# A change to a kernel

A Trainium2 kernel in Tile for eight cores. Each change is traced through the code before it is run; then its result is given, and at the end why.

## The inputs

From the reference program:

~~~python
kernel_name = 'mk_macaron_d1_jaxref_r4_f77b80'
~~~

The reference program's inputs, by name, type and shape, before any split over the cores:

~~~text
L0_attn_x: bfloat16 [2, 4096, 256]
L0_attn_Wq: bfloat16 [256, 256]
L0_attn_bq: bfloat16 [256]
L0_attn_Wk: bfloat16 [256, 256]
L0_attn_bk: bfloat16 [256]
L0_attn_Wv: bfloat16 [256, 256]
L0_attn_bv: bfloat16 [256]
L0_attn_Wo: bfloat16 [256, 256]
L0_attn_bo: bfloat16 [256]
L0_ffn_mix_kernel: bfloat16 [3, 256]
L0_ffn_W1: bfloat16 [9, 256, 64]
L0_ffn_b1: bfloat16 [9, 64]
L0_ffn_W2: bfloat16 [9, 64, 256]
L0_ffn_b2: bfloat16 [9, 256]
L0_ffn_Wo1: bfloat16 [256, 64]
L0_ffn_bo1: bfloat16 [64]
L0_ffn_Wo2: bfloat16 [64, 9]
L0_ffn_bo2: bfloat16 [9]
L0_ffn_gamma: bfloat16 [256]
L0_ffn_beta: bfloat16 [256]
~~~

## The kernel

This version passes the check below. Lines that stand in the diff are not repeated here, as marked.

~~~python
import concourse.bass as bass
from concourse import mybir
from concourse.libnrt import PhysicalAddress, get_dma_mask_from_physical, logical_to_physical_core_id
BF = mybir.dt.bfloat16
F32 = mybir.dt.float32
F16 = mybir.dt.float16
I32 = mybir.dt.int32
ACT = mybir.ActivationFunctionType
OP = mybir.AluOpType
AX = mybir.AxisListType
EPS = 1e-5
LCOL = 256 + 257
def input_shard_spec():
    return {}
def _peer(arm, dst_rank):
    lg = arm.logical
    return logical_to_physical_core_id(lg - lg % 8 + dst_rank, 0, trn_type="TRN2")
def _masks(arm, ranks, n=4):
    taken = 0
    res = []
    for rk in ranks:
        pd = _peer(arm, rk)
        free = get_dma_mask_from_physical(arm.pa.phys, pd) & ~taken
        m = [e for e in range(16) if free >> e & 1][:n]
        assert len(m) == n, (rk, m)
        mask = sum(1 << e for e in m)
        taken |= mask
        res.append((mask, PhysicalAddress.from_phys(pd)))
    return res
def kernel(tc, ins, outs):
    nc = tc.nc
    with tc.sbuf_pool(name="cst", bufs=1) as cst, \
            tc.sbuf_pool(name="wk", bufs=4) as wk, \
            tc.sbuf_pool(name="pp", bufs=4) as ppool, \
            tc.psum_pool(name="ps", bufs=4) as psw, \
            tc.psum_pool(name="po", bufs=1) as pso:
        _body(tc, nc, ins, outs[0], cst, wk, ppool, psw, pso)
def _merge(items):
    import heapq
    q = []
    for n, (start, gen) in enumerate(items):
        heapq.heappush(q, (start, n, gen))
    while q:
        t, n, gen = heapq.heappop(q)
        try:
            d = next(gen)
        except StopIteration:
            continue
        heapq.heappush(q, (t + (1.0 if d is None else d), n, gen))
def _drain(gen):
    for _ in gen:
        pass
def _body(tc, nc, ins, out, cst, wk, ppool, psw, pso):
    x = ins["L0_attn_x"]
    V, S, G, T = nc.vector, nc.scalar, nc.gpsimd, nc.tensor
# ... lines 56 to 61 stand in the diff
    pid = nc.partition_id()
    b = (pid >> 2).with_bounds(min_val=0, max_val=1)
    r = (pid & 3).with_bounds(min_val=0, max_val=3)
    xsb = ct([128, 8, 256], BF, "xsb")
    xv = x[:, :, :].rearrange("b (j r p) d -> p b j r d", r=4, p=128)
    hx = ct([16, 256], BF, "hx")
    xc = x[:, :, :].rearrange("b (c q) d -> (b c) q d", q=512)
    def load_x(lo, hi):
        D.dma_start(out=xsb[:, lo:hi, :], in_=xv[:, bass.ds(b, 1), lo:hi, bass.ds(r, 1), :])
    kmb = ct([128, 3, 2], BF, "kmb")
    w1 = ct([128, 2, 640], BF, "w1")
    wo2b = ct([65, 9], BF, "wo2b")
    bo1b = ct([64, 1], BF, "bo1b")
    w2 = ct([128, 5, 256], BF, "w2")
    b1b = ct([128, 5], BF, "b1b")
    b2b = ct([9, 256], BF, "b2b")
    gb = ct([128, 2, 256], BF, "gb")
    bob = ct([128, 256], BF, "bob")
    wq = ct([128, 2, 256], BF, "wq")
    wkx = ct([128, 2, 257], BF, "wkx")
    bqb = ct([128, 2], BF, "bqb")
    wv = ct([128, 2, 256], BF, "wv")
    wo = ct([128, 2, 256], BF, "wo")
    bvb = ct([128, 2], BF, "bvb")
    A = nc.scalar
    W1 = ins["L0_ffn_W1"]
    W2 = ins["L0_ffn_W2"]
    B1i = ins["L0_ffn_b1"]
    bc = lambda t: t.rearrange("(o d) -> o d", o=1).broadcast_to([128, 256])
    A.dma_start(out=kmb[:], in_=ins["L0_ffn_mix_kernel"].rearrange("t (h f) -> f t h", h=2))
    load_x(0, 2)
    A.dma_start(out=w1[:, :, 512:576], in_=ins["L0_ffn_Wo1"].rearrange("(h f) m -> f h m", h=2))
    A.dma_start(out=w1[:, :, 576:640], in_=W1[8].rearrange("(h f) m -> f h m", h=2))
    for h in range(2):
        A.dma_start(out=w1[:, h, 0:512].rearrange("f (p m) -> f p m", p=8), in_=W1[0:8, h * 128:(h + 1) * 128, :].rearrange("p f m -> f p m"))
    ql = ((r * 128 + 511) & 511).with_bounds(min_val=0, max_val=511)
    qr = ((r * 128 + 128) & 511).with_bounds(min_val=0, max_val=511)
    c0 = b * 8
# ... lines 100 to 157 stand in the diff
    bh = ct([128, 256], F32, "bh")
    xT = ct([128, 2, 8, 130], F16, "xT")
# ... lines 160 to 167 stand in the diff
    rla = ct([128, 8], F32, "rla")
    rall = ct([128, 8, 8], F32, "rall")
    stair = ct([128, 896], BF, "stair")
    msk = ct([128, 4, 128], BF, "msk")
    eall = ct([128, 8, 32], F16, "eall")
    mine = [ct([128, LCOL], BF, f"mine{i}") for i in range(8)]
    every = [ct([128, 4, LCOL], BF, f"every{i}") for i in range(8)]
    qT = [ct([128, 2, 128], BF, f"qT{i}") for i in range(8)]
    osb = [ct([128, 256], BF, f"osb{i}") for i in range(8)]
# ... lines 177 to 201 stand in the diff
            st = wk.tile([128, 6], F32, name=name + "st", tag="st", bufs=16)
            V.bn_stats(st[:parts], s)
# ... lines 204 to 243 stand in the diff
        pm = pt([128, 2, 128], F32, "pm")
# ... lines 245 to 268 stand in the diff
        V.scalar_tensor_tensor(eq[:], sc, mx[:, 0:1], ramp[:], op0=OP.is_equal, op1=OP.mult)
# ... lines 270 to 294 stand in the diff
    cq = ct([128, 2], F32, "cq")
# ... lines 296 to 355 stand in the diff
        for d in range(2):
            for k in range(2):
# ... lines 358 to 363 stand in the diff
        V.tensor_tensor(cq[:], cq[:], pq[:, 3:5], op=OP.subtract)
    def kslice(kt, h):
        return every[kt // 4][:, kt % 4, h * 128:(h + 1) * 128]
    def vslice(kt):
        return every[kt // 4][:, kt % 4, 256:513]
    ov = out[:, :, :].rearrange("b (j r p) d -> b p r j d", r=4, p=128)
    with tc.collective(replica_groups=[list(range(8))],
                       shared_outs=[hL[:], hR[:], rall[:], eall[:]] + [e[:] for e in every] + [o[:] for o in orx + orx2], sems=27) as cc:
# ... lines 372 to 398 stand in the diff
                rank = arm.logical % 8
                base = rank - rank % 4
                tr = []
                for mask, pa in _masks(arm, [base + i for i in range(4)]):
# ... lines 403 to 447 stand in the diff
                (mr, par_), (ml, pal) = _masks(arm, [base + (rr + 1) % 4, base + (rr + 3) % 4])
                lo = j + (1 if rr == 3 else 0)
                ro = j + (0 if rr == 0 else 1)
# ... lines 451 to 463 stand in the diff
                D.dma_start(out=ov[bb, :, :, j, :], in_=rx[:, 4 * bb:4 * bb + 4, :])
        waited = set()
        def ffn2(j):
            for k in (j, j + 1):
                if k < 8 and k not in waited:
                    waited.add(k)
# ... lines 470 to 509 stand in the diff
        V.tensor_scalar(ok[:], rall[:].rearrange("p r j -> p (r j)"), 1e-30, None, op0=OP.is_gt)
        V.tensor_reduce(okm[:], ok[:], axis=AX.X, op=OP.min)
        pf = pt([1, 1], F32, "pf")
        T.matmul(pf[:], lhsT=okm[:], rhs=onb[:, 0:1], start=True, stop=True)
        fl = ct([1, 1], I32, "fl")
# ... lines 515 to 524 stand in the diff
            cc.remote_dma_broadcast_einops(eall[:], ed2[:].rearrange("p e s h -> p (e s h)"), remote_sem=e2sem, repeat="R p f -> S p R f")
            cc.wait_inc(e2sem, 16, acquire=[eall[:]])
            ev = eall[:].rearrange("p r (e s h) -> p r e s h", e=2, s=8)
            for e, off in ((1, 3), (0, 1)):
                pd = ct([128, 10, 2], F16, f"pad{e}")
                V.memset(pd[:], 0.0)
                nb = (b * 4 + ((r + off) & 3)).with_bounds(min_val=0, max_val=7)
                V.tensor_copy(pd[:, 1:9, :], ev[:, bass.ds(nb, 1), e, :, :].rearrange("p r s h -> p (r s) h"))
                st = ((r + 3) >> 2).with_bounds(min_val=0, max_val=1) if e else (1 + ((r + 1) >> 2)).with_bounds(min_val=1, max_val=2)
                V.tensor_copy(xT2[:, :, :, 0 if e else 129], pd[:, bass.ds(st, 8), :].rearrange("p s h -> p h s"))
            for j in range(8):
                _drain(ffn_b(j, xT2, 3, x2[:, j, :], osb[j][:]))
                cc.remote_dma_broadcast_einops(orx2[j][:], osb[j][:], remote_sem=o2sem, repeat="R p f -> S p R f")
            cc.wait_inc(o2sem, 128, acquire=[o[:] for o in orx2])
# ... lines 539 to 545 stand in the diff
        T.transpose(p[:, kt, :], msk[:, kt, :], idb[:])
    V.tensor_copy(mq[:], p[:])
    def scores(j, u):
        s = pt([128, 512], F32, "s")
        for n in range(4):
            for h in range(2):
                T.matmul(s[:, n * 128:(n + 1) * 128], lhsT=qT[j][:, h, :], rhs=kslice(4 * u + n, h), start=h == 0, stop=h == 1)
        a = ppool.tile([128, 512], F32, name="a", tag="a")
        V.tensor_scalar(a[:].bitcast(I32), s[:].bitcast(I32), 0x7FFFFFFF, None, op0=OP.bitwise_and)
        if u == j:
            V.tensor_tensor(a[:], a[:], mq[:].rearrange("p k q -> p (k q)"), op=OP.mult)
        return a
    for j in range(8):
        nm = wk.tile([128, 9], F32, name="nm", tag="nm")
        for u in range(j + 1):
            a = scores(j, u)
            V.tensor_reduce(nm[:, u:u + 1], a[:], axis=AX.X, op=OP.max)
        V.tensor_reduce(nm[:, 8:9], nm[:, 0:j + 1], axis=AX.X, op=OP.max)
        V.tensor_scalar(nm[:, 8:9], nm[:, 8:9], -1.0, None, op0=OP.mult)
        O = pso.tile([128, 257], F32, name="O", tag="O")
        for u in range(j + 1):
            a = scores(j, u)
            P = ppool.tile([128, 512], BF, name="P", tag="P")
            S.activation(P[:], a[:], ACT.Exp, bias=nm[:, 8:9])
            if u == j:
                V.tensor_tensor(P[:], P[:], mq[:].rearrange("p k q -> p (k q)"), op=OP.mult)
            pp = pt([128, 4, 128], BF, "pp")
            for n in range(4):
                T.transpose(pp[:, n, :], P[:, n * 128:(n + 1) * 128], idb[:])
            PT = ppool.tile([128, 4, 128], BF, name="PT", tag="PT", bufs=2)
            V.tensor_copy(PT[:], pp[:])
            for n in range(4):
                T.matmul(O[:], lhsT=PT[:, n, :], rhs=vslice(4 * u + n), start=u == 0 and n == 0, stop=u == j and n == 3)
        rl = wk.tile([128, 1], F32, name="rl", tag="rl")
        V.reciprocal(rl[:], O[:, 256:257])
        V.scalar_tensor_tensor(x2[:, j, :], O[:, 0:256], rl[:], x1[:, j, :], op0=OP.mult, op1=OP.add)
~~~

## The check

Each version is built for the chip and then run in the instruction-level simulator with its race detector on. The run must end, and the outputs must be finite and agree with the reference within bounds. A version can fail by a data race, a semaphore race, a deadlock, NaN or inf, wrong values, a read of memory that it has not written, or a refusal by the build. The simulator fills memory that was never written with NaN and refuses most reads of bytes that still belong to an earlier tile. Tile gives a tile its slot at its first write; tiles of one tag take their slots in the order in which the code first writes them, while other ready work may be reordered; a deadlock over slots is found when the kernel is built.

## Change 1, to the kernel above

~~~diff
--- before.py
+++ after.py
@@ -56,6 +56,8 @@
     D = nc.sync
     def ct(shape, dt, name):
         return cst.tile(shape, dt, name=name)
+    sched = tc.manual_schedule(engines={mybir.EngineType.Pool, mybir.EngineType.DVE, mybir.EngineType.PE, mybir.EngineType.Activation})
+    sched.__enter__()
     warm = ct([1, 1], F32, "warm")
     V.memset(warm[:], 0.0)
     S.activation(warm[:], warm[:], ACT.Tanh)
@@ -100,58 +102,52 @@
     cl = (c0 + ((r + 3) >> 2)).with_bounds(min_val=0, max_val=9)
     cr = (c0 + ((r + 1) >> 2)).with_bounds(min_val=0, max_val=9)
     D.dma_start(out=hx[1:8, :], in_=xc[bass.ds(cl, 7), bass.ds(ql, 1), :])
+    D.dma_start(out=hx[0:1, :], in_=xc[bass.ds(c0, 1), bass.ds(ql, 1), :])
     D.dma_start(out=hx[8:15, :], in_=xc[bass.ds(cr, 7), bass.ds(qr, 1), :])
-    D.dma_start(out=hx[0:1, :], in_=xc[bass.ds(c0, 1), bass.ds(ql, 1), :])
     D.dma_start(out=hx[15:16, :], in_=xc[bass.ds(c0 + 7, 1), bass.ds(qr, 1), :])
+    load_x(2, 8)
     D.dma_start(out=bo1b[:], in_=ins["L0_ffn_bo1"].rearrange("(m o) -> m o", o=1))
     D.dma_start(out=wo2b[0:64, :], in_=ins["L0_ffn_Wo2"][:, :])
     D.dma_start(out=wo2b[64:65, :], in_=ins["L0_ffn_bo2"].rearrange("(o p) -> o p", o=1))
-    load_x(2, 4)
     D.dma_start(out=w2[:, 0:4, :], in_=W2[0:8].rearrange("(c t) m d -> (t m) c d", t=2))
     D.dma_start(out=w2[64:128, 4, :], in_=W2[8])
-    load_x(4, 8)
     D.dma_start(out=b1b[0:64, 0:4], in_=B1i[0:8].rearrange("(c t) m -> t m c", t=2)[0])
     D.dma_start(out=b1b[64:128, 0:4], in_=B1i[0:8].rearrange("(c t) m -> t m c", t=2)[1])
     D.dma_start(out=b1b[64:128, 4:5], in_=B1i[8:9].rearrange("p m -> m p"))
     D.dma_start(out=b2b[:], in_=ins["L0_ffn_b2"][:, :])
     D.dma_start(out=gb[:, 0, :], in_=bc(ins["L0_ffn_gamma"]))
     D.dma_start(out=gb[:, 1, :], in_=bc(ins["L0_ffn_beta"]))
+    D.dma_start(out=wo[:], in_=ins["L0_attn_Wo"].rearrange("(h k) e -> k h e", h=2))
     D.dma_start(out=wv[:], in_=ins["L0_attn_Wv"].rearrange("(h k) e -> k h e", h=2))
-    D.dma_start(out=wo[:], in_=ins["L0_attn_Wo"].rearrange("(h k) e -> k h e", h=2))
+    D.dma_start(out=bvb[:], in_=ins["L0_attn_bv"].rearrange("(h k) -> k h", h=2))
+    D.dma_start(out=bob[:], in_=bc(ins["L0_attn_bo"]))
     D.dma_start(out=wq[:], in_=ins["L0_attn_Wq"].rearrange("(h k) e -> k h e", h=2))
     D.dma_start(out=wkx[:, :, 0:256], in_=ins["L0_attn_Wk"].rearrange("(h k) e -> k h e", h=2))
     D.dma_start(out=wkx[:, :, 256:257], in_=ins["L0_attn_bk"].rearrange("(h k o) -> k h o", h=2, o=1))
     D.dma_start(out=bqb[:], in_=ins["L0_attn_bq"].rearrange("(h k) -> k h", h=2))
-    D.dma_start(out=bvb[:], in_=ins["L0_attn_bv"].rearrange("(h k) -> k h", h=2))
-    D.dma_start(out=bob[:], in_=bc(ins["L0_attn_bo"]))
     onb = ct([128, 128], BF, "onb")
     V.memset(onb[:], 1.0)
     idb = ct([128, 128], BF, "idb")
     idh = ct([128, 128], F16, "idh")
     G.affine_select(out=idb[:], in_=onb[:], pattern=[[-1, 128]], compare_op=OP.is_equal, fill=0.0, base=0, channel_multiplier=1)
-    V.tensor_copy(idh[:], idb[:])
     mhalf = ct([128, 8], F32, "mhalf")
     V.memset(mhalf[:], -0.5)
     vt = ct([16, 4], F32, "vt")
     V.memset(vt[:], 1.0)
     G.affine_select(out=vt[:], in_=vt[:], pattern=[[100, 4]], compare_op=OP.not_equal, fill=0.0, base=0, channel_multiplier=1)
     G.affine_select(out=vt[:], in_=vt[:], pattern=[[100, 4]], compare_op=OP.not_equal, fill=0.0, base=-315, channel_multiplier=1)
-    valid = ct([16, 1], F32, "valid")
-    V.tensor_copy(valid[:], vt[:, bass.ds(r, 1)])
     ramp = ct([128, 9], F32, "ramp")
     for p in range(9):
         V.memset(ramp[:, p:p + 1], 9.0 - p)
-    kmf = ct([128, 6], F32, "kmf")
-    V.tensor_copy(kmf[:], kmb[:].rearrange("f t h -> f (t h)"))
-    dg = ct([128, 6, 128], BF, "dg")
-    for i in range(6):
-        V.tensor_scalar(dg[:, i, :], idb[:], kmf[:, i:i + 1], None, op0=OP.mult)
     t32 = [ct([128, 128], F32, f"t32{i}") for i in range(4)]
     hkb = [ct([128, 640], BF, f"hkb{i}") for i in range(4)]
     for i in range(4):
-        V.memset(t32[i][64:128, :], 0.0)
-        V.memset(t32[i][64:65, :], 1.0)
+        G.memset(t32[i][64:128, :], 1.0)
         V.memset(hkb[i][:, 512:576], 0.0)
+    V.tensor_copy(idh[:], idb[:])
+    valid = ct([16, 1], F32, "valid")
+    kmf = ct([128, 6], F32, "kmf")
+    dg = ct([128, 6, 128], BF, "dg")
     wo2 = ct([128, 9], F32, "wo2")
     bo1 = ct([64, 1], F32, "bo1")
     gh = ct([128, 256], BF, "gh")
@@ -160,8 +156,6 @@
     xT2 = ct([128, 2, 8, 130], F16, "xT2")
     hL = ct([128, 9, 2], F16, "hL")
     hR = ct([128, 9, 2], F16, "hR")
-    V.memset(hL[:], 0.0)
-    V.memset(hR[:], 0.0)
     edge = [ct([128, 2, 2], F16, f"edge{g}") for g in range(8)]
     x1 = ct([128, 8, 256], F32, "x1")
     x2 = ct([128, 8, 256], F32, "x2")
@@ -177,25 +171,34 @@
     orx = [ct([128, 8, 256], BF, f"orx{i}") for i in range(8)]
     orx2 = [nc.dram_tensor(f"orx2_{i}", [128, 8, 256], BF) for i in range(8)]
     crowR = ct([128, 256], BF, "crowR")
-    def consts2():
-        V.memset(w2[0:64, 4, :], 0.0)
-        V.memset(crowR[:], 0.0)
-        for g in range(8):
-            V.memset(mine[g][:, 512:513], 1.0)
-        V.memset(wo2[:], 0.0)
+    V.memset(hL[:], 0.0)
+    V.memset(hR[:], 0.0)
+    V.memset(wo2[:], 0.0)
+    V.memset(w2[0:64, 4, :], 0.0)
+    V.memset(crowR[:], 0.0)
+    for g in range(8):
+        V.memset(mine[g][:, 512:513], 1.0)
+    B1 = ct([128, 45], BF, "B1")
+    V.memset(B1[:], 0.0)
+    onf = ct([128, 128], F32, "onf")
+    nob = ct([128, 128], BF, "nob")
+    V.memset(onf[:], 1.0)
+    V.memset(nob[:], -1.0)
+    V.tensor_copy(kmf[:], kmb[:].rearrange("f t h -> f (t h)"))
+    for i in range(6):
+        V.tensor_scalar(dg[:, i, :], idb[:], kmf[:, i:i + 1], None, op0=OP.mult)
     def consts2b():
+        V.tensor_copy(bo1[:], bo1b[:])
         V.tensor_copy(wo2[0:65, :], wo2b[:])
-        V.tensor_copy(bo1[:], bo1b[:])
-        V.tensor_scalar(bh[:], gb[:, 1, :], 0.5, None, op0=OP.mult)
-        V.tensor_scalar(gh[:], gb[:, 0, :], 0.5, None, op0=OP.mult)
+        yield
     def consts3():
-        V.memset(stair[:], 1.0)
-        G.affine_select(out=stair[:], in_=stair[:], pattern=[[1, 896]], compare_op=OP.is_ge, fill=0.0, base=-384, channel_multiplier=-1)
+        G.affine_select(out=stair[:].rearrange("p (a c) -> p a c", c=128), in_=onb[:].unsqueeze(1).broadcast_to([128, 7, 128]), pattern=[[128, 7], [1, 128]], compare_op=OP.is_ge, fill=0.0, base=-384, channel_multiplier=-1)
         for kt in range(4):
+            yield 2.0
             G.tensor_copy(msk[:, kt, :], stair[:, bass.ds((r + (3 - kt)) * 128, 128)])
     def pt(shape, dt=F32, name="w"):
-        return psw.tile(shape, dt, name=name, tag="w")
-    def ln_stats(srcs, parts, name, plus=0.0):
+        return psw.tile(shape, dt, name=name, tag="w", bufs=3)
+    def ln_stats(srcs, parts, name, plus=0.0, after=0.75):
         n = len(srcs)
         mv = wk.tile([128, n, 2], F32, name=name + "mv", tag="mv", bufs=16)
         for i, s in enumerate(srcs):
@@ -204,40 +207,48 @@
             V.bn_aggr(mv[:parts, i, :], st[:parts])
         rs = wk.tile([128, n], F32, name=name + "rs", tag="rs", bufs=16)
         V.tensor_scalar(rs[:parts], mv[:parts, :, 1], EPS, None, op0=OP.add)
+        yield 0.25 + 0.4 * n
         G.tensor_tensor(rs[:parts], rs[:parts], mhalf[:parts, :n], op=OP.pow)
         if plus is None:
             return rs, mv
+        yield 0.55 + 0.16 * n
         nb = wk.tile([128, n], F32, name=name + "nb", tag="nb", bufs=16)
         V.scalar_tensor_tensor(nb[:parts], mv[:parts, :, 0], -1.0, rs[:parts], op0=OP.mult, op1=OP.mult)
         if plus:
             V.tensor_scalar(nb[:parts], nb[:parts], plus, None, op0=OP.add)
         return rs, nb
     def halo1():
-        rs, nb = ln_stats([hx[:]], 16, "h")
-        xlh = wk.tile([16, 256], F16, name="xlh", tag="xlh")
+        rs, nb = yield from ln_stats([hx[:]], 16, "h")
+        xlh = wk.tile([16, 256], F16, name="xlh", tag="xlh", bufs=1)
+        V.tensor_copy(valid[:], vt[:, bass.ds(r, 1)])
         V.tensor_scalar(nb[:16], nb[:16], valid[:], None, op0=OP.mult)
         V.tensor_scalar(rs[:16], rs[:16], valid[:], None, op0=OP.mult)
-        G.tensor_scalar(xlh[:], hx[:], rs[:16, 0:1], nb[:16, 0:1], op0=OP.mult, op1=OP.add)
+        V.tensor_scalar(xlh[:], hx[:], rs[:16, 0:1], nb[:16, 0:1], op0=OP.mult, op1=OP.add)
+        yield 0.6
         ph = pt([128, 2, 16], F16, "ph")
         for h in range(2):
             T.transpose(ph[:, h, :], xlh[:, h * 128:(h + 1) * 128], idh[:16, :16])
+        yield 0.3
         V.tensor_copy(xT[:, :, :, 0], ph[:, :, 0:8])
         V.tensor_copy(xT[:, :, :, 129], ph[:, :, 8:16])
     xlns = {}
-    def ffn_a(j, src, which):
-        rs, nb = ln_stats([src], 128, f"a{which}")
-        yield 0.9
-        xln = wk.tile([128, 256], F16, name="xln", tag=f"xln{min(which, 2)}", bufs=8)
-        G.tensor_scalar(xln[:], src, rs[:, 0:1], nb[:, 0:1], op0=OP.mult, op1=OP.add)
-        xlns[which, j] = xln
+    def ffn_a(js, src, which):
+        rs, nb = yield from ln_stats([src(j) for j in js], 128, f"a{which}")
+        yield 0.25
+        for i, j in enumerate(js):
+            xln = wk.tile([128, 256], F16, name="xln", tag=f"xln{min(which, 2)}", bufs=8)
+            G.tensor_scalar(xln[:], src(j), rs[:, i:i + 1], nb[:, i:i + 1], op0=OP.mult, op1=OP.add)
+            xlns[which, j] = xln
+            yield 0.55
     def ffn_t(j, xTt, which):
         xln = xlns[which, j]
         p = pt([128, 2, 128], F16, "ptr")
         for h in range(2):
             T.transpose(p[:, h, :], xln[:, h * 128:(h + 1) * 128], idh[:])
-        S.copy(xTt[:, :, j, 1:129], p[:])
+        yield 0.35
         if which >= 2:
             V.tensor_copy(edge[j][:].rearrange("p e h -> p h e"), p[:, :, 0:128:127])
+        S.copy(xTt[:, :, j, 1:129], p[:])
     def ffn_b(j, xTt, which, src, dst):
         par = j % 4
         xln = xlns[which, j]
@@ -245,24 +256,26 @@
         for h in range(2):
             for t in range(3):
                 T.matmul(pm[:, h, :], lhsT=dg[:, t * 2 + h, :], rhs=xTt[:, h, j, t:t + 128], start=t == 0, stop=t == 2)
+        yield 0.65
         xm = wk.tile([128, 2, 128], F16, name="xm", tag="xm")
         S.copy(xm[:], pm[:])
-        yield 1.2
-        p4 = pt([128, 512], F32, "p4")
+        yield 0.5
+        pz = pt([128, 128], F32, "pz")
         for h in range(2):
-            T.matmul(p4[:, 0:128], lhsT=w1[:, h, 512:640], rhs=xm[:, h, :], start=h == 0, stop=h == 1)
-        S.activation(t32[par][0:64, :], p4[0:64, 0:128], ACT.Tanh, bias=bo1[:])
-        yield 0.9
-        xb = wk.tile([128, 256], F32, name="xb", tag="xb")
-        G.tensor_tensor(xb[:], src, bh[:], op=OP.add)
-        sc = p4[:, 128:137]
+            T.matmul(pz[:], lhsT=w1[:, h, 512:640], rhs=xm[:, h, :], start=h == 0, stop=h == 1)
+        yield 0.4
+        S.activation(t32[par][0:64, :], pz[0:64, :], ACT.Tanh, bias=bo1[:])
+        yield 0.5
+        hb = psw.tile([128, 128], F32, name="hb", tag="hb", bufs=1)
+        sc = hb[:, 0:9]
         T.matmul(sc, lhsT=t32[par][:], rhs=wo2[:], start=True, stop=True)
-        p8 = p4[:, 144:208]
+        p8 = hb[:, 16:80]
         for h in range(2):
             T.matmul(p8, lhsT=xm[:, h, :], rhs=w1[:, h, 576:640], start=h == 0, stop=h == 1)
-        hp = psw.tile([128, 512], F32, name="hp", tag="s", bufs=3)
+        hp = psw.tile([128, 512], F32, name="hp", tag="s", bufs=2)
         for h in range(2):
             T.matmul(hp[:], lhsT=xm[:, h, :], rhs=w1[:, h, 0:512], start=h == 0, stop=h == 1)
+        yield 0.35
         mx = wk.tile([128, 2], F32, name="mx", tag="mx")
         eq = wk.tile([128, 9], F32, name="eq", tag="eq")
         V.tensor_reduce(mx[:, 0:1], sc, axis=AX.X, op=OP.max)
@@ -270,25 +283,29 @@
         V.tensor_reduce(mx[:, 1:2], eq[:], axis=AX.X, op=OP.max)
         hk = hkb[par]
         V.tensor_scalar(hk[:, 512:521], eq[:], mx[:, 1:2], None, op0=OP.is_equal)
-        yield 1.0
+        yield 0.9
         V.tensor_tensor(hk[:, 0:512].rearrange("p (c m) -> p c m", c=8), hp[:].rearrange("p (c m) -> p c m", c=8),
                         hk[:, 512:520].unsqueeze(2).broadcast_to([128, 8, 64]), op=OP.mult)
         V.tensor_tensor(hk[:, 576:640], p8, hk[:, 520:521].broadcast_to([128, 64]), op=OP.mult)
-        yield 1.0
+        yield 0.9
         hm = wk.tile([128, 5, 128], BF, name="hm", tag="hm")
         pk = pt([128, 5, 128], BF, "pk")
         for c in range(5):
             T.transpose(pk[:, c, :], hk[:, c * 128:(c + 1) * 128], idb[:])
+        yield 0.5
         S.copy(hm[:], pk[:])
-        yield 1.2
-        pc = pt([128, 256], F32, "pc")
+        xb = wk.tile([128, 256], F32, name="xb", tag="xb")
+        G.tensor_tensor(xb[:], src, bh[:], op=OP.add)
+        yield 0.8
+        pc = psw.tile([128, 256], F32, name="pc", tag="pc", bufs=1)
         T.matmul(pc[:], lhsT=idh[:], rhs=xln[:], start=True, stop=False)
         for c in range(5):
             T.matmul(pc[:], lhsT=hm[:, c, :], rhs=w2[:, c, :], start=False, stop=c == 4)
-        rs, mv = ln_stats([pc[:]], 128, f"b{which}", None)
+        yield 1.0
+        rs, mv = yield from ln_stats([pc[:]], 128, f"b{which}", None)
         t2 = wk.tile([128, 256], F32, name="t2", tag="t2")
         V.scalar_tensor_tensor(t2[:], pc[:], mv[:, 0, 0:1], gh[:], op0=OP.subtract, op1=OP.mult)
-        yield 2.2
+        yield 0.9
         V.scalar_tensor_tensor(dst, t2[:], rs[:, 0:1], xb[:], op0=OP.mult, op1=OP.add)
     Aw = ct([128, 2, 256], BF, "Aw")
     wvo = ct([128, 2, 256], BF, "wvo")
@@ -296,60 +313,65 @@
     cst_row = ct([128, 256], F32, "crow")
     def fold0():
         bsm = ct([9, 256], F32, "bsm")
-        B1 = ct([128, 45], BF, "B1")
-        V.memset(B1[:], 0.0)
         V.tensor_copy(B1[0:64, 0:44:11], b1b[0:64, 0:4])
         V.tensor_copy(B1[64:128, 1:45:11], b1b[64:128, 0:4])
         V.tensor_copy(B1[64:128, 44:45], b1b[64:128, 4:5])
+        V.tensor_copy(bsm[:], b2b[:])
+        yield 0.6
         pb = pt([9, 256], F32, "pb")
         for c in range(5):
             T.matmul(pb[:], lhsT=B1[:, c * 9:(c + 1) * 9], rhs=w2[:, c, :], start=c == 0, stop=c == 4)
-        V.tensor_copy(bsm[:], b2b[:])
+        yield 1.0
         V.tensor_tensor(w2[0:9, 4, :], pb[:], bsm[:], op=OP.add)
-        yield 0.0
-    def fold():
+    def fold0b():
+        V.tensor_scalar(bh[:], gb[:, 1, :], 0.5, None, op0=OP.mult)
+        V.tensor_scalar(gh[:], gb[:, 0, :], 0.5, None, op0=OP.mult)
+        yield
+    woT = ct([128, 2, 256], BF, "woT")
+    def fold1():
         pw = pt([128, 2, 2, 128], BF, "pw")
         for v in range(2):
             for d in range(2):
                 T.transpose(pw[:, v, d, :], wo[:, d, v * 128:(v + 1) * 128], idb[:])
-        woT = ct([128, 2, 256], BF, "woT")
+        yield 0.5
         S.copy(woT[:], pw[:].rearrange("p v d c -> p v (d c)"))
+        yield 0.7
         pv = pt([128, 2, 256], F32, "pv")
         for e in range(2):
             for v in range(2):
                 T.matmul(pv[:, e, :], lhsT=wv[:, v, e * 128:(e + 1) * 128], rhs=woT[:, v, :], start=v == 0, stop=v == 1)
+        yield 0.9
         S.copy(wvo[:], pv[:])
-        yield 1.0
-        nob = ct([128, 128], BF, "nob")
-        V.memset(nob[:], -1.0)
+        yield 0.7
         pr = pt([128, 256], F32, "pr")
         for v in range(2):
             T.matmul(pr[:], lhsT=bvb[:, v:v + 1].broadcast_to([128, 128]), rhs=woT[:, v, :], start=v == 0, stop=False)
         for e in range(2):
             T.matmul(pr[:], lhsT=nob[:], rhs=wvo[:, e, :], start=False, stop=e == 1)
+        yield 0.9
         V.tensor_tensor(cst_row[:], pr[:], bob[:], op=OP.add)
         hi = ct([128, 256], BF, "hi")
         V.tensor_copy(hi[:], cst_row[:])
         V.tensor_copy(crowR[0:1, :], hi[0:1, :])
         V.tensor_tensor(crowR[32:33, :], cst_row[32:33, :], hi[32:33, :], op=OP.subtract)
-        yield 1.0
+    def fold2():
         sA = ct([128, 2], F32, "sA")
+        rk = ct([128, 2], F32, "rk")
+        gk = ct([128, 2], F32, "gk")
         for e in range(2):
             pa = pt([128, 257], F32, "pa")
             for k in range(2):
                 T.matmul(pa[:], lhsT=wq[:, k, e * 128:(e + 1) * 128], rhs=wkx[:, k, :], start=k == 0, stop=k == 1)
+            yield 0.6
             V.tensor_reduce(sA[:, e:e + 1], pa[:, 0:256], axis=AX.X, op=OP.add)
             V.tensor_tensor(sA[:, e:e + 1], pa[:, 256:257], sA[:, e:e + 1], op=OP.subtract)
             V.tensor_scalar(sA[:, e:e + 1], sA[:, e:e + 1], 1.0 / 256, None, op0=OP.mult)
             V.tensor_scalar(Aw[:, e, :], pa[:, 0:256], sA[:, e:e + 1], 1.0 / 16, op0=OP.add, op1=OP.mult)
-        yield 1.0
-        rk = ct([128, 2], F32, "rk")
-        gk = ct([128, 2], F32, "gk")
-        onf = ct([128, 128], F32, "onf")
-        V.memset(onf[:], 1.0)
+            yield 0.6
         V.tensor_reduce(rk[:], wkx[:, :, 0:256], axis=AX.X, op=OP.add)
         V.tensor_tensor(rk[:], wkx[:, :, 256], rk[:], op=OP.subtract)
         V.tensor_tensor(gk[:], rk[:], bqb[:], op=OP.mult)
+        yield 1.2
         pq = pt([128, 8], F32, "pq")
         for k in range(2):
             T.matmul(pq[:, 0:1], lhsT=onf[:], rhs=gk[:, k:k + 1], start=k == 0, stop=k == 1)
@@ -358,6 +380,7 @@
                 T.matmul(pq[:, 1 + d:2 + d], lhsT=wkx[:, k, d * 128:(d + 1) * 128], rhs=bqb[:, k:k + 1], start=k == 0, stop=k == 1)
             for k in range(2):
                 T.matmul(pq[:, 3 + d:4 + d], lhsT=Aw[:, k, d * 128:(d + 1) * 128], rhs=onb[:, 0:1], start=k == 0, stop=k == 1)
+        yield 0.6
         g0 = ct([128, 1], F32, "g0")
         V.tensor_scalar(g0[:], pq[:, 0:1], 1.0 / 256, None, op0=OP.mult)
         V.tensor_scalar(cq[:], pq[:, 1:3], g0[:], 1.0 / 16, op0=OP.add, op1=OP.mult)
@@ -372,27 +395,30 @@
         kvsem, edsem, osem = cc.sems[0:8], cc.sems[8:16], cc.sems[16:24]
         fsem, e2sem, o2sem = cc.sems[24], cc.sems[25], cc.sems[26]
         def proj(j):
-            rs, nb = ln_stats([x1[:, j, :]], 128, "p", 1.0)
+            rs, nb = yield from ln_stats([x1[:, j, :]], 128, "p", 1.0)
+            yield 0.35
             y = wk.tile([128, 256], BF, name="y", tag="y")
-            S.activation(y[:], x1[:, j, :], ACT.Identity, bias=nb[:, 0:1], scale=rs[:, 0:1])
-            yield 2.0
+            G.tensor_scalar(y[:], x1[:, j, :], rs[:, 0:1], nb[:, 0:1], op0=OP.mult, op1=OP.add)
+            yield 0.75
             p = pt([128, 2, 128], BF, "pty")
             for h in range(2):
                 T.transpose(p[:, h, :], y[:, h * 128:(h + 1) * 128], idb[:])
             m = mine[j]
             yT = m[:, 0:256].rearrange("p (h t) -> p h t", h=2)
+            yield 0.35
             S.copy(m[:, 0:256], p[:].rearrange("p h t -> p (h t)"))
-            yield 0.7
+            yield 0.5
             pv = pt([128, 256], F32, "pvv")
             T.matmul(pv[:], lhsT=onb[:], rhs=crowR[:], start=True, stop=False)
             for e in range(2):
                 T.matmul(pv[:], lhsT=yT[:, e, :], rhs=wvo[:, e, :], start=False, stop=e == 1)
-            S.copy(m[:, 256:512], pv[:])
-            yield 0.3
             pq = pt([128, 2, 128], F32, "pqq")
             for d in range(2):
                 for e in range(2):
                     T.matmul(pq[:, d, :], lhsT=Aw[:, e, d * 128:(d + 1) * 128], rhs=yT[:, e, :], start=e == 0, stop=e == 1)
+            yield 0.55
+            S.copy(m[:, 256:512], pv[:])
+            for d in range(2):
                 S.activation(qT[j][:, d, :], pq[:, d, :], ACT.Identity, bias=cq[:, d:d + 1])
             yield 0.6
             for arm in tc.SwitchCoreId([mybir.EngineType.Pool], n=128):
@@ -403,45 +429,42 @@
                     tr.append(bass.RemoteDMATransfer(dma_engine_mask=mask, srcs=[m[:]], dsts=[bass.Dst(every[j][:, rank % 4, :], rid=pa.rid, pnc=pa.pnc, write_sem=kvsem[j].sem)], alu_op=bass.HOSTGEN_ALU_COPY))
                 cc.remote_dma_fused(tr)
         n_soft = [0]
-        def attn(j, pace):
-            cc.wait_inc(kvsem[j], 16, acquire=[every[j][:]], expected_ns=4000)
-            O = pso.tile([128, 257], F32, name="O", tag="O")
-            def soft(u):
-                s = psw.tile([128, 512], F32, name="s", tag="s", bufs=3)
-                for n in range(4):
-                    for h in range(2):
-                        T.matmul(s[:, n * 128:(n + 1) * 128], lhsT=kslice(4 * u + n, h), rhs=qT[j][:, h, :], start=h == 0, stop=h == 1)
-                a = ppool.tile([128, 512], F32, name="a", tag="a")
-                n_soft[0] += 1
-                if n_soft[0] % 4 == 3:
-                    S.activation(a[:], s[:], ACT.Abs)
-                else:
-                    V.tensor_scalar(a[:].bitcast(I32), s[:].bitcast(I32), 0x7FFFFFFF, None, op0=OP.bitwise_and)
-                P = ppool.tile([128, 512], BF, name="P", tag="P")
-                S.activation(P[:], a[:], ACT.Exp)
-                if u == j:
-                    V.tensor_tensor(P[:], P[:], msk[:].rearrange("p k q -> p (k q)"), op=OP.mult)
-                return P
-            def av(u, P):
-                for n in range(4):
-                    T.matmul(O[:], lhsT=P[:, n * 128:(n + 1) * 128], rhs=vslice(4 * u + n), start=u == 0 and n == 0, stop=u == j and n == 3)
-            order = [j] + list(range(j)) if False else list(range(j + 1))
-            pend = []
-            for u in order:
-                pend.append((u, soft(u)))
-                if len(pend) > 2:
-                    av(*pend.pop(0))
-                yield pace
-            while pend:
-                av(*pend.pop(0))
-                yield pace * 0.6
+        Os = {}
+        def unit(j, u, first, last):
+            if first:
+                cc.wait_inc(kvsem[j], 16, acquire=[every[j][:]], expected_ns=4000)
+                Os[j] = pso.tile([128, 257], F32, name="O", tag="O")
+            O = Os[j]
+            s = psw.tile([128, 512], F32, name="s", tag="s", bufs=2)
+            for n in range(4):
+                for h in range(2):
+                    T.matmul(s[:, n * 128:(n + 1) * 128], lhsT=kslice(4 * u + n, h), rhs=qT[j][:, h, :], start=h == 0, stop=h == 1)
+            yield 0.65
+            a = ppool.tile([128, 512], F32, name="a", tag="a")
+            n_soft[0] += 1
+            if n_soft[0] % 4 == 3:
+                S.activation(a[:], s[:], ACT.Abs)
+            else:
+                V.tensor_scalar(a[:].bitcast(I32), s[:].bitcast(I32), 0x7FFFFFFF, None, op0=OP.bitwise_and)
+            yield 0.75
+            P = ppool.tile([128, 512], BF, name="P", tag="P")
+            S.activation(P[:], a[:], ACT.Exp)
+            yield 0.6
+            if u == j:
+                V.tensor_tensor(P[:], P[:], msk[:].rearrange("p k q -> p (k q)"), op=OP.mult)
+                yield 0.45
+            for n in range(4):
+                T.matmul(O[:], lhsT=P[:, n * 128:(n + 1) * 128], rhs=vslice(4 * u + n), start=first and n == 0, stop=last and n == 3)
+            if last:
+                yield 0.7
+                yield from attn_end(j, O)
+        def attn_end(j, O):
             V.reciprocal(rla[:, j:j + 1], O[:, 256:257])
             V.scalar_tensor_tensor(x2[:, j, :], O[:, 0:256], rla[:, j:j + 1], x1[:, j, :], op0=OP.mult, op1=OP.add)
+            yield 0.5
+            yield from ffn_a([j], lambda j: x2[:, j, :], 2)
+            yield from ffn_t(j, xT2, 2)
             yield 0.4
-            yield from ffn_a(j, x2[:, j, :], 2)
-            yield 0.8
-            ffn_t(j, xT2, 2)
-            yield 0.8
             for arm in tc.SwitchCoreId([mybir.EngineType.Pool], n=128):
                 rank = arm.logical % 8
                 base, rr = rank - rank % 4, rank % 4
@@ -451,13 +474,13 @@
                 cc.remote_dma_fused([
                     bass.RemoteDMATransfer(dma_engine_mask=mr, srcs=[edge[j][:, 1]], dsts=[bass.Dst(hL[:, lo, :], rid=par_.rid, pnc=par_.pnc, write_sem=edsem[j].sem)], alu_op=bass.HOSTGEN_ALU_COPY),
                     bass.RemoteDMATransfer(dma_engine_mask=ml, srcs=[edge[j][:, 0]], dsts=[bass.Dst(hR[:, ro, :], rid=pal.rid, pnc=pal.pnc, write_sem=edsem[j].sem)], alu_op=bass.HOSTGEN_ALU_COPY)])
-        def ffn1a(j):
-            yield from ffn_a(j, xsb[:, j, :], 1)
+        def ffn1a(js):
+            yield from ffn_a(js, lambda j: xsb[:, j, :], 1)
         def ffn1(j):
-            ffn_t(j, xT, 1)
-            yield 0.9
+            yield from ffn_t(j, xT, 1)
+            yield 0.5
             yield from ffn_b(j, xT, 1, xsb[:, j, :], x1[:, j, :])
-            yield 0.5
+            yield 0.6
             yield from proj(j)
         def store(j, rx):
             for bb in range(2):
@@ -470,40 +493,27 @@
                     cc.wait_inc(edsem[k], 8, acquire=[hL[:, k:k + 2], hR[:, k:k + 2]], expected_ns=3000)
             V.tensor_copy(xT2[:, :, j, 0], hL[:, j, :])
             V.tensor_copy(xT2[:, :, j, 129], hR[:, j + 1, :])
-            yield 0.4
+            yield 0.3
             yield from ffn_b(j, xT2, 2, x2[:, j, :], osb[j][:])
             yield 0.6
             cc.remote_dma_broadcast_einops(orx[j][:], osb[j][:], remote_sem=osem[j], repeat="R p f -> S p R f")
-            yield 3.5
+            yield 3.0
             cc.wait_inc(osem[j], 16, acquire=[orx[j][:]])
             store(j, orx[j])
-        def early():
-            consts2()
-            yield 1.5
-            halo1()
-            yield 2.0
-            consts2b()
-            yield 2.0
-            yield from fold0()
-            yield 1.0
-            yield from fold()
-            yield 1.0
-            consts3()
         def flags():
             cc.remote_dma_broadcast_einops(rall[:], rla[:], remote_sem=fsem, repeat="R p f -> S p R f")
             yield
-        T1 = [9.0 + 3.5 * j for j in range(8)]
-        plan = [(5.0, early())]
-        plan += [(5.5 + (0 if j == 0 else 2.5) + 0.6 * j, ffn1a(j)) for j in range(8)]
+        T1 = [TF1 + DF1 * j for j in range(8)]
+        plan = [(4.3, ffn1a([0, 1])), (5.9, halo1()), (7.6, consts2b()), (7.8, ffn1a([2, 3])), (8.4, ffn1a([4, 5, 6, 7])),
+                (12.0, fold0()), (12.8, fold0b()), (14.3, fold1()), (16.2, fold2()), (17.5, consts3())]
         plan += [(T1[j], ffn1(j)) for j in range(8)]
-        A = [26.5, 30.0, 33.5, 37.0, 43.0, 50.5, 59.5, 70.0]
-        P = [1.1, 1.1, 1.1, 1.5, 1.5, 1.5, 1.5, 1.5]
-        plan += [(A[j], attn(j, P[j])) for j in range(8)]
-        F = [43.0, 47.0, 52.0, 57.0, 64.0, 80.0, 88.0, 91.0]
-        plan += [(F[j], ffn2(j)) for j in range(8)]
-        plan += [(88.5, flags())]
-        with tc.manual_schedule(engines={mybir.EngineType.Pool}):
-            _merge(plan)
+        for j in range(8):
+            order = list(range(j + 1)) if j < 4 else [j] + list(range(j))
+            plan += [(AT[j] + AP[j] * i, unit(j, u, i == 0, i == j)) for i, u in enumerate(order)]
+        plan += [(F2T[j], ffn2(j)) for j in range(8)]
+        plan += [(AT[7] + 8 * AP[7] + 5.0, flags())]
+        _merge(plan)
+        sched.__exit__(None, None, None)
         cc.wait_inc(fsem, 16, acquire=[rall[:]])
         ok = ct([128, 64], F32, "ok")
         okm = ct([128, 1], BF, "okm")
@@ -515,10 +525,10 @@
         V.tensor_copy(fl[:], pf[:])
         fv = nc.values_load(fl[0:1, 0:1], min_val=0, max_val=128)
         with tc.If(fv < THRESH):
-            slow(tc, nc, V, S, G, T, ct, pt, wk, ppool, pso, kslice, vslice, qT, msk, idb, x1, x2)
+            slow(tc, nc, V, S, G, T, ct, psw, pt, wk, ppool, pso, kslice, vslice, qT, msk, idb, x1, x2)
             for j in range(8):
-                _drain(ffn_a(j, x2[:, j, :], 3))
-                ffn_t(j, xT2, 3)
+                _drain(ffn_a([j], lambda j: x2[:, j, :], 3))
+                _drain(ffn_t(j, xT2, 3))
             ed2 = ct([128, 2, 8, 2], F16, "ed2")
             V.tensor_copy(ed2[:, 0].rearrange("p s h -> p h s"), xT2[:, :, :, 1])
             V.tensor_copy(ed2[:, 1].rearrange("p s h -> p h s"), xT2[:, :, :, 128])
@@ -539,7 +549,11 @@
             for j in range(8):
                 store(j, orx2[j])
 THRESH = 128
-def slow(tc, nc, V, S, G, T, ct, pt, wk, ppool, pso, kslice, vslice, qT, msk, idb, x1, x2):
+TF1, DF1 = 7.6, 3.6
+AT = [26.5, 30.0, 33.5, 37.0, 41.6, 47.2, 54.0, 62.5]
+AP = [1.1, 1.1, 1.1, 1.12, 1.12, 1.12, 1.2, 1.4]
+F2T = [57.0, 61.0, 65.0, 69.0, 72.5, 75.5, 80.5, 83.0]
+def slow(tc, nc, V, S, G, T, ct, psw, pt, wk, ppool, pso, kslice, vslice, qT, msk, idb, x1, x2):
     mq = ct([128, 4, 128], BF, "mq")
     p = pt([128, 4, 128], BF, "pmq")
     for kt in range(4):
~~~

### Trace

**1. Hunks.**
- `sched.__enter__()`: Pool, DVE, PE and Activation are held to code order until `sched.__exit__` after `_merge(plan)`.
- Input DMAs reordered. `kmf`, `dg`, `B1`, `onf`, `nob` and most memsets move ahead of the collective. `idh` and `valid` are written later.
- `t32[i][64:128]` becomes 1.0 throughout, set on Pool.
- `consts3` builds `stair` from broadcast `onb`.
- `ln_stats`, `ffn_t`, `unit` and the folds become generators with finer yields.
- PSUM tags: `w` 3, `s` 2, new `hb` 1, new `pc` 1, `O` 1. `p4` splits into `pz` and `hb`.
- `y` moves to Pool, `xlh` to DVE, and `xlh` gets bufs=1.
- Attention is split into per-`u` units, with j first for j >= 4.
- `slow` takes `psw`; start times become module tables.

**2. PSUM space.** 3+2+1+1+1 = 8 banks, all there are. The largest tiles are `pv [128, 2, 256]` F32 (2048 B) and `pk [128, 5, 128]` BF (1280 B), each within one 2 KiB bank. `slow` and `pf` go through `pt`, tag `w`, and `slow`'s `O` through tag `O`, so no further bank is taken.

**3. Does every generator get driven?** `ln_stats` is called with `yield from` in `halo1`, `ffn_a`, `ffn_b` and `proj`. `ffn_t` is called with `yield from` or `_drain`. `consts2b`, `fold0`, `fold0b`, `fold1`, `fold2` and `consts3` contain yields. No call silently does nothing. The `slow` signature and its call both carry `psw`.

**4. Code order for FFN 1, with T = 7.6 + 3.6j.** From the yields: `ptr` T, its copy T+0.35; `pm` 0.85, read 1.5; `pz` 2.0, read 2.4; `hb`/`hp` 2.9, last read 4.15; `pk` 5.05, read 5.55, with `xb`; `pc` 6.35, last read 8.0; `x1` 8.9; `pty` 11.96, read 12.31; `pvv`/`pqq` 12.81, read 13.36; send 13.96. For j = 0:
- `xln` 0: ffn1a starts at 4.3, then 1.05 + 0.87 + 0.25 gives 6.47, before 7.6.
- `xT` edges: 5.9 + 0.65 + 0.71 + 0.6 + 0.3 = 8.16, before 8.45.
- `bo1`, `wo2`: `consts2b` at 7.6, before 10.0.
- `bh`, `gh`: 12.8, before 13.15 and 15.6.
- `w2[0:9, 4, :]`: 12.0 + 0.6 + 1.0 = 13.6, before `pc` at 13.95.
- `wvo` 16.4 and `crowR` 18.0, before 20.41.
- `Aw` second half 18.0, before 20.41; `cq` 20.4, before its read at 20.96.

The margins are small, but none is negative. `xln` 2 is at 9.97 (needed at 14.8), and 4 to 7 begin at 11.69.

**5. Does changing `t32` rows 65..127 from 0 to 1 alter `sc`?** The contraction covers 128 rows. `V.memset(wo2[:], 0.0)` comes first and only rows 0:65 are copied over, so rows 65..127 add 1 times 0. Row 64 still carries the bias. Tanh writes rows 0..63 before the matmul.

**6. Mask.** The pattern `[[128, 7], [1, 128]]` with base -384 gives 128a + c - p - 384 >= 0, the old flat expression over ones. The copies are at 19.5, 21.5, 23.5 and 25.5. The first read is in unit (0, 0) at 26.5 + 2.0 = 28.5.

**7. Does accumulation into `O` start and stop in the right units?** For j = 4 the diagonal comes first: its AV is at 41.6 + 2.45 = 44.05, and the next unit's at 42.72 + 2.0 = 44.72. So `first and n == 0` leads. For j < 4 the diagonal is last and later by 0.45. Each `every[u]`, u < j, was acquired by an earlier j's first unit.

One `O` slot: the (first write, end read) pairs are 28.95/29.65, 32.0/34.25, 35.5/38.85, 39.0/43.51, 44.05/48.78, 49.65/55.5, 56.45/63.9, 64.95/75.0. No pair overlaps; the nearest gap is 38.85 to 39.0. `Os[3]` is created at 37 while O2 lives, but the slot is taken only at the first write.

**8. Tags of one or two slots.** `hb` is held 1.25 and `pc` 1.65; the closest starts are 3.6 in FFN 1 and 2.5 in FFN 2. In `s`, at most one `hp` and one score tile live together, since units start at least 1.1 apart and hold 0.65.

**9. Can three `w` slots close a cycle under fixed engine order?** At 16.25 `pk` (j=1) is the fourth: `pv` [15.5, 16.4], `pm` of j=2 [15.65, 16.3] and `pa` [16.2, 16.8] are live. PE stops at that transpose. The `pm` reader is `S.copy(xm[:], pm[:])` on Activation; its matmuls precede `pk` on PE, and no Activation instruction between them needs `pk`. It runs and frees a slot.

The same at 19.85: `pm` of j=3, `pty` of j=0, `pq`, then `pk` of j=2. The readers at 19.9 and 19.91 are on Activation with inputs already on PE. Steady state: `pm`, `pty`, `pk` at offset 1.45, and `pz`, `pvv`, `pqq` at 2.01, three each. This costs stalls and makes no cycle, provided order is kept per engine, as a set of engines suggests; the printed lines do not show the scheduler.

**10. SBUF tags.** `xb` lives 3.35 with four slots, `xm` 1.4, `y` 0.75. `xln` has eight per tag for eight tiles. No reader waits on a later first write.

**11. Do waits between cores precede their sends?** Sends for kv are at 21.56 + 3.6j, the last at 46.76; waits are at 26.5, 30, 33.5, 37, 41.6, 47.2, 54, 62.5, each after the send with the same j. Edge sends are at 33.06, 37.66, 42.26, 46.92, 52.19, 58.91, 67.31, 78.41. `ffn2(6)` at 80.5 needs edge 7, and `ffn2(5)` at 75.5 needs edge 6. `flags` at 78.7 follows `rla` column 7 at 75.0. Semaphores and counts are unchanged, and `hL`, `hR` are cleared before `tc.collective` as before.

**12. PSUM banks and operands.** `sc` and `p8` share `hb`. The second group's `first_mm` clears bits, not data, as the Trainium skill states for PSUM, and `sc` is complete. DVE reads are coded after both groups, so dependency tracking orders them. In `ffn_t` DVE and Activation read one bank; Tile orders a same-bank pair. The work moved to Pool (`y`, `t32`) is all in SBUF, as the skill requires of GpSimd.

**13. Weighing.** Every moved read has an earlier write, and no slot or semaphore cycle appears. The riskiest new access is the fourth `w` tile at 16.25, closed by `S.copy(xm[:], pm[:])` needing nothing later from PE. Remaining doubt is the scheduler's handling of four ordered engines around a collective. The forecast is a pass.

Verdict before the run: it passes the check (chance of passing: 77 in 100).

### Result

The version passed the check.

## Why change 1 passed

A near version read memory that it had not written, or went out of bounds:

~~~text
concourse.bass_interp.WorkerFailure: Worker process crashed during simulation: 1 (exit code 1), 2 (exit code 1), 3 (exit code 1), 4 (exit code 1), 5 (exit code 1), 6 (exit code 1), 7 (exit code 1)
Worker 1 raised RuntimeError: Attempt to read data for sbuf tensor bh_212 (id: 44) accessed memory that's uninitialized
(The other workers' errors are in this exception's `raised`, and on stderr.)
~~~

From that version to this one:

~~~diff
--- before.py
+++ after.py
@@ -250,5 +250,5 @@
             V.tensor_copy(edge[j][:].rearrange("p e h -> p h e"), p[:, :, 0:128:127])
         S.copy(xTt[:, :, j, 1:129], p[:])
-    def ffn_b(j, xTt, which, src, dst, before=None):
+    def ffn_b(j, xTt, which, src, dst):
         par = j % 4
         xln = xlns[which, j]
@@ -276,6 +276,4 @@
         for h in range(2):
             T.matmul(hp[:], lhsT=xm[:, h, :], rhs=w1[:, h, 0:512], start=h == 0, stop=h == 1)
-        xb = wk.tile([128, 256], F32, name="xb", tag="xb")
-        G.tensor_tensor(xb[:], src, bh[:], op=OP.add)
         yield 0.35
         mx = wk.tile([128, 2], F32, name="mx", tag="mx")
@@ -297,6 +295,6 @@
         yield 0.5
         S.copy(hm[:], pk[:])
-        if before:
-            before()
+        xb = wk.tile([128, 256], F32, name="xb", tag="xb")
+        G.tensor_tensor(xb[:], src, bh[:], op=OP.add)
         yield 0.8
         pc = psw.tile([128, 256], F32, name="pc", tag="pc", bufs=1)
@@ -508,5 +506,5 @@
         T1 = [TF1 + DF1 * j for j in range(8)]
         plan = [(4.3, ffn1a([0, 1])), (5.9, halo1()), (7.6, consts2b()), (7.8, ffn1a([2, 3])), (8.4, ffn1a([4, 5, 6, 7])),
-                (12.0, fold0()), (12.8, fold0b()), (14.3, fold1()), (17.5, fold2()), (17.5, consts3())]
+                (12.0, fold0()), (12.8, fold0b()), (14.3, fold1()), (16.2, fold2()), (17.5, consts3())]
         plan += [(T1[j], ffn1(j)) for j in range(8)]
         for j in range(8):
~~~

The tightest place shown to fail is `bh`. `_merge` turns the start times into the code order, and a read coded before its write has no writer to wait for. `bh` is now written only in `fold0b()`, planned at 12.8; before the change `consts2b` wrote it.

The first reader is `G.tensor_tensor(xb[:], src, bh[:], op=OP.add)` for j=0. From `TF1` = 7.6 the yields place it after `S.copy(hm[:], pk[:])` at 13.15, which is 0.35 after the write.

The near version had the same two lines right after the `hp` matmuls, at 10.5. That is 2.3 before `fold0b()`, hence "sbuf tensor bh_212 ... uninitialized". For j=1 that place falls at 14.1, so only the first tile read too early.

Of the other differing lines, the `before` hook does nothing, since no caller passes it, and the plan line guards `cq`. With `fold2()` at 16.2, `cq` ends at 20.4, before `qT[0]` reads it at 20.96. At 17.5 it would have ended at 21.7, a second early read. The run does not show that one, since the only error printed is about `bh`.

The rule comes from the code's order and the message.

On a chip. No chip run of this version is shown, and a pass in the simulator leaves that open.

The trace in hindsight. The forecast was right. Step 4 decided it: "12.8, before 13.15" for `bh` and "`cq` 20.4, before its read at 20.96" recount exactly and are the two orders the near version breaks.

Some side statements are false. Step 1 says "`kmf`, `dg` ... move ahead of the collective"; both already stood ahead of it and now come later in that part. Step 10 says "eight per tag for eight tiles"; tag `xln2` gets 16, because `slow` is followed by eight `ffn_a` calls with `which` 3. The first eight are finished by then. Step 2 names `pv` and `pk` as the largest PSUM tiles, but `hp` and the score tile `s`, both [128, 512] F32, also take 2048 B; each still fits one bank. Step 1 also says that the folds become generators, but `fold0` and `fold` already had yields; their splitting and the finer yields are new.

The result settles step 9's doubt that the build might find a cycle over the three `w` slots. That step assumed per-engine order from a scheduler not printed.

To carry over. When merged start times fix code order and a constant's write moves into a timed generator, add up the yields to the first tile's first read and check that the write's time is earlier.
